# Inverse-transform pass re-pipelined: row halves as the unit of work, whole-channel input buffers held two samples deep, all column results of a sample kept on chip

A Trainium2 kernel in raw Bass, reviewed for correctness before it was run.

## The reference

~~~python
import numpy as np
import jax
import jax.numpy as jnp
def _softmax(x, axis=-1):
    return jax.nn.softmax(x, axis=axis)
def _gelu(x):
    return jax.nn.gelu(x, approximate=True)
def _silu(x):
    return jax.nn.silu(x)
def _sigmoid(x):
    return jax.nn.sigmoid(x)
def _layernorm(x, axis=-1, eps=1e-5):
    m = jnp.mean(x, axis=axis, keepdims=True)
    v = jnp.var(x, axis=axis, keepdims=True)
    return (x - m) / jnp.sqrt(v + eps)
def _scatter_add(tgt, idx, src, axis=0):
    return tgt.at[idx].add(src)
def _segment_sum(src, seg, n):
    return jax.ops.segment_sum(src, seg, n)
kernel_name = 'mk_conv_preact_d4_conv_nhwc32_b369cd'
def setup_inputs(seed: int = 0):
    np.random.seed(seed)
    _w = jnp.asarray
    def _rec_inputs():
        import jax
        import jax.numpy as jnp
        _gk = jax.random.key(seed)
        x = 0.0003368 + 1 * jax.random.normal(jax.random.fold_in(_gk, 1), (16, 224, 224, 32), jnp.float32)
        return x
    x = _rec_inputs()
    def _L0_conv_setup():
        import jax, jax.numpy as jnp
        import numpy as np
        from jax import lax
        MAX_SCALE = 4
        SCALES = [2 ** i for i in range(1, MAX_SCALE + 1)]
        EPS_K = 1e-07
        BN_EPS = 0.001
        def sample_min_max_scaling(x):
            mn = jnp.min(x, axis=(1, 2, 3), keepdims=True)
            mx = jnp.max(x, axis=(1, 2, 3), keepdims=True)
            return (x - mn) / (mx - mn + EPS_K)
        def box_sum(x, r):
            c = x.shape[-1]
            kernel = jnp.ones((r, r, 1, c), dtype=x.dtype)
            return lax.conv_general_dilated(x, kernel, window_strides=(1, 1), padding='SAME', dimension_numbers=('NHWC', 'HWIO', 'NHWC'), feature_group_count=c)
        key = jax.random.key(seed)
        B, H, W, C = (16, 224, 224, 32)
        x = jax.random.normal(key, (B, H, W, C), dtype=jnp.float32)
        return {'x': x, 'gamma': jnp.ones((C,), jnp.float32), 'beta': jnp.zeros((C,), jnp.float32), 'moving_mean': jnp.zeros((C,), jnp.float32), 'moving_var': jnp.ones((C,), jnp.float32)}
    _L0_conv_all = _L0_conv_setup()
    _L0_conv_in = {k: v for k, v in _L0_conv_all.items() if k in ('gamma', 'beta', 'moving_mean', 'moving_var', )}
    del _L0_conv_all
    def _L1_conv_setup():
        import jax, jax.numpy as jnp
        import numpy as np
        KX = 32
        KY = 32
        def dct_matrix(N):
            n = jnp.arange(N, dtype=jnp.float32)
            k = n[:, None]
            D = jnp.cos(jnp.pi * (n[None, :] + 0.5) * k / N)
            scale = jnp.where(jnp.arange(N) == 0, jnp.sqrt(1.0 / N), jnp.sqrt(2.0 / N))
            return (D * scale[:, None]).astype(jnp.float32)
        key = jax.random.key(seed)
        ks = jax.random.split(key, 5)
        B, nX, nY, dv = (16, 256, 256, 32)
        x = jax.random.normal(ks[0], (B, nX, nY, dv), dtype=jnp.float32)
        R_real = jax.random.uniform(ks[1], (KX, KY, dv, dv), dtype=jnp.float32)
        R_imag = jax.random.uniform(ks[2], (KX, KY, dv, dv), dtype=jnp.float32)
        W = jax.random.normal(ks[3], (dv, dv), dtype=jnp.float32) * (1.0 / np.sqrt(dv))
        b = jax.random.normal(ks[4], (dv,), dtype=jnp.float32) * 0.05
        return {'x': x, 'R_real': R_real, 'R_imag': R_imag, 'W': W, 'b': b}
    _L1_conv_all = _L1_conv_setup()
    _L1_conv_in = {k: v for k, v in _L1_conv_all.items() if k in ('R_real', 'R_imag', 'W', 'b', )}
    del _L1_conv_all
    def _L2_conv_setup():
        import jax, jax.numpy as jnp
        import numpy as np
        from jax import lax
        LENGTH = 7
        SIGMA = 1.5
        CHANNELS = 32
        def gaussian_kernel(length, sigma):
            axis = jnp.linspace(-(length - 1) / 2.0, (length - 1) / 2.0, length)
            g = jnp.exp(-0.5 * axis ** 2 / sigma ** 2)
            k = jnp.outer(g, g)
            return (k / jnp.sum(k)).astype(jnp.float32)
        key = jax.random.key(seed)
        kx, = jax.random.split(key, 1)
        x = jax.random.normal(kx, (8, 512, 512, CHANNELS), dtype=jnp.float32)
        k2d = gaussian_kernel(LENGTH, SIGMA)
        W = jnp.broadcast_to(k2d[:, :, None, None], (LENGTH, LENGTH, 1, CHANNELS)).astype(jnp.float32)
        b = jnp.zeros((CHANNELS,), dtype=jnp.float32)
        return {'x': x, 'W': W, 'b': b}
    _L2_conv_all = _L2_conv_setup()
    _L2_conv_in = {k: v for k, v in _L2_conv_all.items() if k in ('W', 'b', )}
    del _L2_conv_all
    def _L3_conv_setup():
        import jax, jax.numpy as jnp
        import jax.scipy.fft as jsp_fft
        import numpy as np
        B, NX, NY, DV = (4, 512, 512, 32)
        KX, KY = (64, 64)
        key = jax.random.key(seed)
        k1, k2, k3 = jax.random.split(key, 3)
        x = jax.random.normal(k1, (B, NX, NY, DV), dtype=jnp.float32)
        R_real = jax.random.uniform(k2, (DV, DV, KX, KY), dtype=jnp.float32)
        R_imag = jax.random.uniform(k3, (DV, DV, KX, KY), dtype=jnp.float32)
        return {'x': x, 'R_real': R_real, 'R_imag': R_imag}
    _L3_conv_all = _L3_conv_setup()
    _L3_conv_in = {k: v for k, v in _L3_conv_all.items() if k in ('R_real', 'R_imag', )}
    del _L3_conv_all
    return {
        "x": x,
        "L0_conv_gamma": _L0_conv_in["gamma"],
        "L0_conv_beta": _L0_conv_in["beta"],
        "L0_conv_moving_mean": _L0_conv_in["moving_mean"],
        "L0_conv_moving_var": _L0_conv_in["moving_var"],
        "L1_conv_R_real": _L1_conv_in["R_real"],
        "L1_conv_R_imag": _L1_conv_in["R_imag"],
        "L1_conv_W": _L1_conv_in["W"],
        "L1_conv_b": _L1_conv_in["b"],
        "L2_conv_W": _L2_conv_in["W"],
        "L2_conv_b": _L2_conv_in["b"],
        "L3_conv_R_real": _L3_conv_in["R_real"],
        "L3_conv_R_imag": _L3_conv_in["R_imag"],
    }
def reference(x, L0_conv_gamma, L0_conv_beta, L0_conv_moving_mean, L0_conv_moving_var, L1_conv_R_real, L1_conv_R_imag, L1_conv_W, L1_conv_b, L2_conv_W, L2_conv_b, L3_conv_R_real, L3_conv_R_imag):
    import jax
    import jax.numpy as jnp
    def _L0_conv_ref(x, gamma, beta, moving_mean, moving_var):
        import jax, jax.numpy as jnp
        import numpy as np
        from jax import lax
        MAX_SCALE = 4
        SCALES = [2 ** i for i in range(1, MAX_SCALE + 1)]
        EPS_K = 1e-07
        BN_EPS = 0.001
        def sample_min_max_scaling(x):
            mn = jnp.min(x, axis=(1, 2, 3), keepdims=True)
            mx = jnp.max(x, axis=(1, 2, 3), keepdims=True)
            return (x - mn) / (mx - mn + EPS_K)
        def box_sum(x, r):
            c = x.shape[-1]
            kernel = jnp.ones((r, r, 1, c), dtype=x.dtype)
            return lax.conv_general_dilated(x, kernel, window_strides=(1, 1), padding='SAME', dimension_numbers=('NHWC', 'HWIO', 'NHWC'), feature_group_count=c)
        x = sample_min_max_scaling(x)
        measures = jnp.stack([box_sum(x, r) for r in SCALES], axis=-1)
        log_scales = jnp.log(jnp.asarray(SCALES, dtype=x.dtype))
        log_measures = jnp.log(measures + EPS_K)
        mean_ls = jnp.mean(log_scales)
        mean_lm = jnp.mean(log_measures, axis=-1, keepdims=True)
        dls = log_scales - mean_ls
        num = jnp.sum((log_measures - mean_lm) * dls, axis=-1)
        den = jnp.sum(dls ** 2)
        alphas = num / den
        return (alphas - moving_mean) / jnp.sqrt(moving_var + BN_EPS) * gamma + beta
    def _L1_conv_ref(x, R_real, R_imag, W, b):
        import jax, jax.numpy as jnp
        import numpy as np
        KX = 32
        KY = 32
        def dct_matrix(N):
            n = jnp.arange(N, dtype=jnp.float32)
            k = n[:, None]
            D = jnp.cos(jnp.pi * (n[None, :] + 0.5) * k / N)
            scale = jnp.where(jnp.arange(N) == 0, jnp.sqrt(1.0 / N), jnp.sqrt(2.0 / N))
            return (D * scale[:, None]).astype(jnp.float32)
        B, nX, nY, dv = x.shape
        R = R_real + 1j * R_imag
        D = dct_matrix(nY)
        v = jnp.moveaxis(x, -1, -3)
        v = jnp.einsum('kn,bcxn->bcxk', D, v)
        v = jnp.fft.rfft(v, axis=-2, norm='ortho')
        vt = v[..., :KX, :KY]
        vt = jnp.einsum('ijab,ejab->eiab', R, vt)
        nXf = nX // 2 + 1
        spec = jnp.zeros((B, dv, nXf, nY), dtype=vt.dtype).at[..., :KX, :KY].set(vt)
        u = jnp.fft.irfft(spec, n=nX, axis=-2, norm='ortho')
        u = jnp.einsum('kn,bcxk->bcxn', D, u)
        v_out = jnp.moveaxis(u, -3, -1)
        w = x @ W.T + b
        return jax.nn.relu(v_out + w)
    def _L2_conv_ref(x, W, b):
        import jax, jax.numpy as jnp
        import numpy as np
        from jax import lax
        LENGTH = 7
        SIGMA = 1.5
        CHANNELS = 32
        def gaussian_kernel(length, sigma):
            axis = jnp.linspace(-(length - 1) / 2.0, (length - 1) / 2.0, length)
            g = jnp.exp(-0.5 * axis ** 2 / sigma ** 2)
            k = jnp.outer(g, g)
            return (k / jnp.sum(k)).astype(jnp.float32)
        C = x.shape[-1]
        y = lax.conv_general_dilated(x, W, window_strides=(1, 1), padding='SAME', dimension_numbers=('NHWC', 'HWIO', 'NHWC'), feature_group_count=C)
        return jax.nn.relu(y + b) * SIGMA ** 2
    def _L3_conv_ref(x, R_real, R_imag):
        import jax, jax.numpy as jnp
        import jax.scipy.fft as jsp_fft
        import numpy as np
        B, NX, NY, DV = (4, 512, 512, 32)
        KX, KY = (64, 64)
        R = R_real + 1j * R_imag
        kX, kY = R.shape[-2:]
        nX = x.shape[1]
        xt = jnp.moveaxis(x, -1, -3)
        xd = jsp_fft.dct(xt, type=2, axis=-1, norm='ortho')
        xf = jnp.fft.rfft(xd, axis=-2, norm='ortho')
        nXf, nY = xf.shape[-2:]
        xtr = xf[..., :kX, :kY]
        y = jnp.einsum('ijab,ejab->eiab', R, xtr)
        yp = jnp.pad(y, ((0, 0), (0, 0), (0, nXf - kX), (0, nY - kY)))
        yr = jnp.fft.irfft(yp, n=nX, axis=-2, norm='ortho')
        yd = jsp_fft.idct(yr, type=2, axis=-1, norm='ortho')
        return jnp.moveaxis(yd, -3, -1)
    def _gn(v, G=16, eps=1e-5):
        B_, H_, W_, C_ = v.shape
        g = v.reshape(B_, H_, W_, G, C_ // G)
        m = jnp.mean(g, axis=(1, 2, 4), keepdims=True)
        s = jnp.var(g, axis=(1, 2, 4), keepdims=True)
        return ((g - m) / jnp.sqrt(s + eps)).reshape(v.shape)
    def _ln_c(v, eps=1e-6):
        m = jnp.mean(v, axis=-1, keepdims=True)
        s = jnp.var(v, axis=-1, keepdims=True)
        return (v - m) / jnp.sqrt(s + eps)
    def _ln_t(v, eps=1e-5):
        m = jnp.mean(v, axis=-1, keepdims=True)
        s = jnp.var(v, axis=-1, keepdims=True)
        return (v - m) / jnp.sqrt(s + eps)
    def _to_tokens(v):
        B_, H_, W_, C_ = v.shape
        return v.reshape(B_, H_ * W_, C_)
    def _from_tokens(t, like):
        return t.reshape(like.shape)
    x = x + _L0_conv_ref(_gn(x), L0_conv_gamma, L0_conv_beta, L0_conv_moving_mean, L0_conv_moving_var)
    x = x + _L1_conv_ref(_gn(x), L1_conv_R_real, L1_conv_R_imag, L1_conv_W, L1_conv_b)
    x = x + _L2_conv_ref(_gn(x), L2_conv_W, L2_conv_b)
    x = x + _L3_conv_ref(_gn(x), L3_conv_R_real, L3_conv_R_imag)
    return x
_drawn_inputs = setup_inputs
def setup_inputs(seed=0):
    import zlib
    import numpy as np
    out = dict(_drawn_inputs(seed))
    spreads = {'L0_conv_gamma': (1.0, 0.2),
     'L0_conv_beta': (0.0, 0.316),
     'L0_conv_moving_mean': (0.0, 0.313),
     'L0_conv_moving_var': (1.0, 0.2),
     'L2_conv_b': (0.0, 0.425)}
    factors = {'L1_conv_b': 8.0}
    for name, (base, spread) in spreads.items():
        noise = np.random.default_rng([zlib.crc32(name.encode()), seed]).standard_normal(out[name].shape)
        drawn = base * np.exp(spread * noise) if base else spread * noise
        out[name] = jnp.asarray(drawn.astype(out[name].dtype))
    for name, factor in factors.items():
        out[name] = (out[name] * factor).astype(out[name].dtype)
    return out
~~~

## The kernel before

This version passed the check below.

Parts that the change does not touch are left out, as marked.

~~~python
import numpy as np
import concourse.bass as bass
from concourse import mybir
from contextlib import ExitStack
F32 = mybir.dt.float32
ALU = mybir.AluOpType
ACT = mybir.ActivationFunctionType
AX = mybir.AxisListType
H = 224
W = 224
C = 32
G = 16
T = 2
P = 128
ROW0 = (0, H - P)
ONCE = (slice(0, H // 2), slice(P - H // 2, P))
HALF = W // 2
CG = 4
NCG = C // CG
YQ = 28
NYQ = W // YQ
GN_EPS = 1e-5
ROWSTAT = 1.0 / (2 * H)
NP = 4
NY = W // NP
NB = 9
RB = 26
PADR = 3
ROWS2 = RB * NB + 6
ROWS3 = RB * NB
PAD = 8
WP = 240
SCALES = (16, 8, 2, 4)
LEVEL = {2: 0, 4: 1, 8: 2}
# ... lines 35 to 54 left out
class GroupStats:
    def __init__(self, sb, name, segments, count, ahead=False, rows=P):
        self.segments, self.count, self.nrows = segments, count, rows
        self.bn = sb(name + "_bn", [rows, segments, G, 6])
# ... lines 59 to 76 left out
    def dve_deviations(self, dve, steps, st, sem):
# ... lines 78 to 89 left out
        dve.scalar_tensor_tensor(out=pairs, in0=self.bn[:].rearrange("p s g v -> p (s g) v")[:, :, 2:6:3],
                                 scalar=1.0 / self.count, in1=pairs, op0=ALU.mult,
                                 op1=ALU.add).then_inc(sem, 1)
    def pe_variance(self, pe, st, once, tile_of, sem):
        for s in range(self.segments):
# ... lines 95 to 97 left out
    def dve_variance(self, dve, steps, st, sem):
        steps.done(dve.tensor_reduce(self.t1[:], st[:, C:2 * C].rearrange("p (g k) -> p g k", k=2),
                                     axis=AX.X, op=ALU.add))
        steps.settle()
        dve.tensor_scalar(self.var[:], self.t1[:], GN_EPS, None, ALU.add).then_inc(sem, 1)
    def dve_scales(self, dve, steps):
        newton(dve, steps, self.var[:], self.rs[:], self.t1[:], self.t2[:])
# ... lines 105 to 125 left out
class Scope(ExitStack):
# ... lines 127 to 129 left out
    def sb(self, name, shape, dtype=F32):
        return self.enter_context(self.nc.sbuf_tensor(self.prefix + name, shape, dtype))
    def ps(self, name, shape):
        return self.enter_context(self.nc.psum_tensor(self.prefix + name, shape, F32))
    def sem(self, name):
        return self.enter_context(self.nc.semaphore(self.prefix + name))
def pass_fractal(nc, B, d, keep):
    UN = NCG * T
    with Scope(nc, "a_") as z:
        X = z.sb("X", [P, 2, T, W, C])
        H0 = z.sb("H0", [P, WP, CG])
        Hb = z.sb("H", [P, 2, 3, WP, CG])
        L = z.sb("L", [P, 2, len(SCALES), W, CG])
        X1 = z.sb("X1", [P, 4, W, CG])
        Zs = z.sb("Zs", [YQ * CG, 2, NYQ, 2, 64])
        SO = z.sb("SO", [P, 512])
# ... lines 146 to 157 left out
        MM = z.sb("MM", [P, 2, C])
# ... lines 159 to 167 left out
        PS = z.ps("PS", [P, 8, 512])
# ... lines 169 to 195 left out
        def _(sp):
# ... lines 197 to 199 left out
            for k, name in enumerate(("gamma", "beta", "mean", "var")):
                sp.dma_start(par4[:, k, :], d[name].rearrange("(a c) -> a c", a=1).to_broadcast([P, C]))\
                  .then_inc(sem["const_in"], 16)
            def load(s, t):
                sp.dma_start(X[:, s.par, t], d["x"][s.e, ROW0[t]:ROW0[t] + P]).then_inc(x_in[s.par][t], 16)
            def finish(s, following):
# ... lines 206 to 231 left out
        def _(pool):
            pool.memset(ones2[:], 1.0)
            pool.memset(eps[:], 1e-7)
            pool.memset(H0[:], 0.0)
            pool.memset(half[:], -0.5).then_inc(sem["setup"], 1)
            pool.memset(credit[:, 0:1], 0.0).then_inc(sem["modes_out"], 1)
            pool.memset(credit[:, 1:2], 0.0).then_inc(sem["modes_stored"], 32)
            def root(stats, k):
                pool.wait_ge(sem["root_in"], k)
                pool.tensor_tensor(stats.rs[:], stats.var[:], half[:, 0:G], ALU.pow).then_inc(sem["root_out"], 1)
            pool.wait_ge(sem["setup"], 1)
            pool.wait_ge(sem["root_in"], 1)
            pool.tensor_tensor(mv[:, 1], mv[:, 0], half[:], ALU.pow).then_inc(sem["root_out"], 1)
            root(sx, 2)
            root(sx, 3)
# ... lines 247 to 256 left out
        def _(act):
# ... lines 258 to 288 left out
            def put_back(s, u):
                cg, t = divmod(u, T)
                after(act, sem["x1_ready"], U(s, u) + 1)
                act.activation(X[:, s.par, t, :, cg * CG:cg * CG + CG], X1[:, u % 4], ACT.Copy)                   .then_inc(sem["x_back"], 1)
            def keep_rows_done(s, cg):
                after(act, sem["modes_ready"], s.e * 4 + (cg // 2 - 1))
                after(act, sem["zps_ready"], s.e * NCG + (cg + 1))
                act.activation(Zs[:, cg // 2 % 2, :, cg % 2, :], PS[0:YQ * CG, 4 + cg % 2, :].rearrange("p (y q) -> p y q", q=64),
                               ACT.Copy).then_inc(sem["zev_done"], 1)
            def body(prev, cur, nxt):
                for u in range(UN):
# ... lines 300 to 315 left out
                    if prev and u == 6:
                        after(act, sem["modes_ready"], prev.e * 4 + 4)
                        after(act, sem["modes_stored"], prev.e * 32 + 32)
                        act.activation(SO[:], PS[:, 6, :], ACT.Copy).then_inc(sem["modes_out"], 1)
                    if cur and u >= 5 and u % 2 == 1:
                        keep_rows_done(cur, (u - 5) // 2)
# ... lines 322 to 328 left out
        def _(pe):
            def boxes(s, u):
                after(pe, sem["h_ready"], U(s, u) + 1)
                for j in range(4):
# ... lines 333 to 343 left out
                    last.then_inc(sem["m_ready"], 1)
            def over_rows(s, cg, part):
                after(pe, sem["x1_ready"], U(s, 2 * cg + 2))
                after(pe, sem["zev_done"], s.e * NCG + (cg - 1))
# ... lines 348 to 352 left out
                if part == 1:
                    last.then_inc(sem["zps_ready"], 1)
            def over_columns(s, j):
                after(pe, sem["zev_done"], s.e * NCG + (2 * j + 2))
                if j == 0:
# ... lines 358 to 405 left out
        def _(dve):
            steps = Steps(dve, sem["dve_step"])
            dve.wait_ge(sem["const_in"], 9 * 16)
            dve.wait_ge(sem["setup"], 1)
            dve.tensor_scalar(mv[:, 0], par4[:, 3], 0.001, None, ALU.add).then_inc(sem["root_in"], 1)
            dve.wait_ge(sem["root_in"], 1)
            dve.wait_ge(sem["root_out"], 1)
# ... lines 413 to 421 left out
            def sums(s, u, level):
# ... lines 423 to 434 left out
                else:
                    dve.tensor_tensor(h[:, 2, CG * 4:CG * 236], h[:, 1, CG * 2:CG * 234],
                                      h[:, 1, CG * 6:CG * 238], ALU.add).then_inc(sem["h_ready"], 1)
            def combine(s, u):
                after(dve, sem["ln_done"], U(s, u) * 4 + 4)
# ... lines 440 to 442 left out
                dve.scalar_tensor_tensor(out=lu[:, 0], in0=lu[:, 0], scalar=3.0, in1=lu[:, 1],
                                         op0=ALU.mult, op1=ALU.add).then_inc(sem["t_ready"], 1)
            def add(s, u):
                cg, t = divmod(u, T)
                after(dve, sem["z_ready"], U(s, u) + 1)
# ... lines 448 to 564 left out
def mix_modes(nc, name, B, pairs, d, spec, out, R, acol, bcol, groups=1):
    SC = 128
    SLOTS = SC // 4
# ... lines 568 to 570 left out
    with Scope(nc, name) as z:
        Rb = z.sb("R", [P, 2, SC, 64])
        Xb = z.sb("X", [P, 2, B, SC])
        XB = z.sb("XB", [P, 2, SC, 2, 16])
        Yb = z.sb("Y", [P, 2, SLOTS, 64])
        corr = z.sb("corr", [C, n, B])
        PS = z.ps("PS", [P, 8, 512])
# ... lines 578 to 582 left out
        def _(sp):
            def load(sc, par):
                sp.dma_start(Rb[:, par], R[:, bass.ds(sc * SC, SC), :]).then_inc(in_[par], 16)
                if parts == 1:
# ... lines 587 to 603 left out
        def _(dve):
            dve.memset(corr[:], 0.0).then_inc(step, 1)
            dve.wait_ge(step, 1)
            dve.tensor_scalar(corr[:, 0, :], bcol[0:C, :], float(W), None, ALU.mult).then_inc(step, 1)
            dve.wait_ge(step, 2)
            dve.wait_ge(blank, 1)
            def prepare(sc, par, i):
                dve.wait_ge(in_[par], i * (16 + 16 * parts) + (16 + 16 * parts))
                for h in range(2):
# ... lines 613 to 616 left out
                    last = dve.tensor_tensor(XB[rows, par, :, h, 0:B].rearrange("p m e -> p e m"), Xb[rows, par],
                                             acol[rows, :].unsqueeze(2).to_broadcast([64, B, SC]), ALU.mult)
                last.then_inc(step, 1)
                dve.wait_ge(step, i * 2 + (3 + par))
                dve.tensor_tensor(XB[0:C, par, 0, 0, 0:B], XB[0:C, par, 0, 0, 0:B],
                                  corr[:, bass.ds(sc, 1), :].squeeze(1), ALU.add).then_inc(ready, 1)
            def collect(i, par):
                after(dve, out_[par], i * 128)
                dve.wait_ge(mixed, i * 4 + (2 * par + 2))
                dve.tensor_copy(Yb[:, par, SLOTS // 2:].rearrange("p s v -> p (s v)"),
                                PS[:, 4 * par + 2:4 * par + 4, :].rearrange("p k v -> p (k v)")).then_inc(high, 1)
            def turn(i, more):
                for par in range(2):
                    if par == 0 or more:
# ... lines 631 to 657 left out
        def _(act):
            def turn(i):
                for par in range(2):
# ... lines 661 to 667 left out
                    for j in range(4):
                        for h in range(2):
                            act.dma_start(out[:, h, bass.ds((i * 2 + par) * SC + SLOTS * j, SLOTS), :],
                                          Yb[32 * j + 16 * h:32 * j + 16 * h + B, par]).then_inc(out_[par], 16)
            turn(0)
            with act.Fori(1, n // 2) as i:
                turn(i)
            for par in range(2):
                act.wait_ge(out_[par], (n // 2) * 128)
def pass_spectral(nc, B, d, keep):
    NQ = W // 16
    PAIRS = NQ // 2
    UNITS = PAIRS * T
    RING = 7
    CHUNKS = C // 4
    with Scope(nc, "c_") as z:
        XC = z.sb("XC", [P, RING, 2, 16 * C])
        XO = z.sb("XO", [P, 2, T, NP, C, NY])
        UT = z.sb("UT", [C, 16, 2, 64])
        V = z.sb("V", [P, 2, HALF, C])
        XT = z.sb("XT", [P, 2, 2, 512])
        Wbd = z.sb("Wbd", [P, P])
        Ws = z.sb("Ws", [P, 2, P])
        WT = z.sb("WT", [C, C])
# ... lines 692 to 700 left out
        PS = z.ps("PS", [P, 8, 512])
        ST = PS[:, 6, :]
# ... lines 703 to 720 left out
        def _(sp):
            for dst, src in ((Wbd, d["wbd"]), (WT, d["wt"]), (bias, d["b1"]), (Di, d["Di1"]), (Gr, d["G1"]),
                             (once, d["once1"]), (ident, d["ident"])):
                sp.dma_start(dst[:], src).then_inc(sem["const_in"], 16)
            def load(e, n):
                p, t = divmod(n, T)
                sp.dma_start(XC[:, n % RING],
                             d["x1"][e, ROW0[t]:ROW0[t] + P].rearrange("r (h q y) c -> r h q (y c)", h=2, q=PAIRS)[:, :, p])\
                  .then_inc(xin[n % RING], 16)
            def body(e, par, prev, nxt):
                if e is None:
                    return
                for n in range(UNITS):
                    sp.wait_ge(sem["f_done"], e * UNITS + (n + 1))
                    if n + RING < UNITS:
                        load(e, n + RING)
# ... lines 737 to 746 left out
        def _(pool):
            for h in range(2):
                pool.dma_start(UT[:, :, h, :], d["y1"][0, h].rearrange("(a b) v -> b a v", b=C))\
                    .then_inc(sem["ys_in"], 16)
            pool.memset(half[:], -0.5).then_inc(sem["setup"], 1)
            pool.memset(zero[:], 0.0).then_inc(sem["setup"], 1)
            pool.wait_ge(sem["setup"], 2)
            for r0, n in ((0, PADR), (PADR + H, ROWS2 - PADR - H)):
                for e in range(B):
                    pool.dma_start(d["x2"][e, r0:r0 + n].rearrange("r p c y -> r (p c y)")
                                   .rearrange("r (k v) -> (r k) v", k=8), zero[0:8 * n, :]).then_inc(sem["pads"], 16)
            def load_modes(e):
                after(pool, sem["vps_ready"], e * CHUNKS)
                for h in range(2):
                    pool.dma_start(UT[:, :, h, :], d["y1"][e, h].rearrange("(a b) v -> b a v", b=C))\
                        .then_inc(sem["ys_in"], 16)
            def root(e):
                pool.wait_ge(sem["root_in"], e + 1)
                pool.tensor_tensor(st.rs[:], st.var[:], half[:], ALU.pow).then_inc(sem["root_out"], 1)
            load_modes(1)
            load_modes(2)
# ... lines 768 to 774 left out
        def _(pe):
            def over_columns(e, k):
                if k == 0:
                    pe.wait_ge(sem["ys_ready"], e + 1)
                after(pe, sem["vev_done"], e * CHUNKS + k)
                for j in range(4):
                    for h in range(2):
                        last = pe.matmul(PS[64 * h:64 * h + 64, 7, j * HALF:j * HALF + HALF],
                                         UT[:].rearrange("b a h (q c) -> b (a h q) c", c=C)[:, :, 4 * k + j],
                                         Di[:, h * HALF:h * HALF + HALF], start=True, stop=True)
                last.then_inc(sem["vps_ready"], 1)
            def turn_x(e, n):
                pe.wait_ge(xin[n % RING], e * 32 + (16 * (n // RING) + 16))
                for h in range(2):
                    after(pe, sem["xt_done"], e * (2 * UNITS) + (2 * n - 1 + h))
# ... lines 790 to 792 left out
            def row_sums(e, par, n):
# ... lines 794 to 800 left out
                for h in range(2):
                    pe.wait_ge(sem["xt_done"], e * (2 * UNITS) + (2 * n + 1 + h))
                    for j in range(4):
                        last = pe.matmul(PS[:, bank + h, j * P:j * P + P], XT[:, n % 2, h, j * P:j * P + P], Ws[:, par],
                                         start=False, stop=(j == 3))
                last.then_inc(sem["f_ready"], 1)
            def body(e, par, prev, nxt):
                if e is None:
# ... lines 809 to 812 left out
                    return
                pe.wait_ge(sem["vev_done"], e * CHUNKS + CHUNKS)
                pe.wait_ge(sem["w_ready"], e + 1)
                for n in range(UNITS):
# ... lines 817 to 838 left out
        def _(act):
            def keep_columns(e, par, k):
                if k == 0:
                    after(act, sem["f_ready"], e * UNITS - UNITS)
                act.wait_ge(sem["vps_ready"], e * CHUNKS + (k + 1))
                act.activation(V[:, par, :, 4 * k:4 * k + 4],
                               PS[:, 7, 0:4 * HALF].rearrange("a (c y) -> a y c", c=4), ACT.Copy)\
                   .then_inc(sem["vev_done"], 1)
            def keep_x(e, n):
                after(act, sem["f_ready"], e * UNITS + (n - 1))
                for h in range(2):
                    act.wait_ge(sem["xt_ready"], e * (2 * UNITS) + (2 * n + 1 + h))
                    act.activation(XT[:, n % 2, h, :], PS[:, h, :], ACT.Copy).then_inc(sem["xt_done"], 1)
            def body(e, par, prev, nxt):
                if e is None:
# ... lines 854 to 866 left out
        def _(dve):
# ... lines 868 to 875 left out
            def modes(e):
                dve.wait_ge(sem["ys_in"], e * 32 + 32)
                dve.tensor_tensor(UT[0:1, 0, 0, 0:C], UT[0:1, 0, 0, 0:C], cst[:, bass.ds(e, 1), :].squeeze(1),
                                  ALU.add).then_inc(sem["ys_ready"], 1)
            def weights(e, par):
                after(dve, sem["f_ready"], e * UNITS - UNITS)
# ... lines 882 to 896 left out
            def body(e, par, prev, nxt):
                if e is None:
                    dve.wait_ge(sem["f_done"], prev * UNITS + UNITS)
                    for i in range(T * G):
                        last = statistics(1, i)
# ... lines 902 to 905 left out
                for n in range(UNITS):
# ... lines 907 to 909 left out
                    if n == 3 and nxt is not None:
                        modes(nxt)
                    dve.wait_ge(sem["f_ready"], e * UNITS + (n + 1))
                    for h in range(2):
                        q = p + PAIRS * h
                        for ph in range(NP):
                            last = dve.scalar_tensor_tensor(
# ... lines 917 to 920 left out
                                op0=ALU.max, op1=ALU.add)
                    last.then_inc(sem["f_done"], 1)
                    if prev is not None:
                        if n == 0:
                            dve.wait_ge(sem["f_done"], prev * UNITS + UNITS)
                        if n < 8:
                            for i in range(4 * n, 4 * n + 4):
# ... lines 928 to 939 left out
def pass_conv(nc, B, d, keep):
    R = H // 2
    NW = NB * NY
    with Scope(nc, "d_") as z:
# ... lines 944 to 948 left out
        XR = z.sb("XR", [R, 2, T, NP, CG, NY])
        XP = z.sb("XP", [R, 2, CG, T, NP, NY])
        Zs = z.sb("Zs", [HALF, 2, P * C])
        SO = z.sb("SO", [P, 2, 512])
# ... lines 953 to 962 left out
        PS = z.ps("PS", [P, 8, 512])
        ST = PS[:, 7, :]
# ... lines 965 to 971 left out
        NCONST = 5
        bands_in = [z.sem(f"bands_in{k}") for k in range(2)]
        BANDS = (0, 12, C)
# ... lines 975 to 989 left out
        def _(sp):
            def load(e, cg):
                for ph in range(NP):
                    sp.dma_start(X2[32 * ph:32 * ph + 32, cg % 4].rearrange("r b c y -> r b (c y)"),
                                 blocks[e, ph, :, :, cg * CG * NY:(cg + 1) * CG * NY]).then_inc(x2in[cg % 4], 16)
            def store(e, cg):
                for ph in range(NP):
                    rows = slice(32 * ph + PADR, 32 * ph + PADR + RB)
                    sp.dma_start(d["x3"][e, :, ph, cg * CG:cg * CG + CG, :].rearrange("(b r) c y -> r b (c y)", r=RB),
                                 X3[rows, cg % 2].rearrange("r b c y -> r b (c y)")).then_inc(x3out[cg % 2], 16)
            def body(e, prev, more):
                if e is None:
                    return
# ... lines 1003 to 1023 left out
        def _(pool):
# ... lines 1025 to 1028 left out
            with pool.Fori(0, B) as e:
                pool.wait_ge(sem["root_in"], e + 1)
                pool.tensor_tensor(st.rs[:], st.var[:], half[:], ALU.pow).then_inc(sem["root_out"], 1)
        @block.tensor
        def _(pe):
            def conv(e, c):
# ... lines 1035 to 1039 left out
                last.then_inc(sem["conv_ready"], 1)
            def over_rows(e, cg):
                pe.wait_ge(sem["xp_ready"], e * NCG + (cg + 1))
                after(pe, sem["zev_done"], e * NCG + (cg - 1))
# ... lines 1044 to 1049 left out
                last.then_inc(sem["zps_ready"], 1)
            def over_columns(e, quarter):
                if quarter == 0:
                    pe.wait_ge(sem["zev_done"], e * NCG + NCG)
# ... lines 1054 to 1059 left out
                last.then_inc(sem["modes_ready"], 1)
            def body(e, prev, more):
                for c in range(C):
                    if prev is None and c in BANDS:
# ... lines 1064 to 1085 left out
        def _(act):
# ... lines 1087 to 1099 left out
            def keep_rows_done(e, cg):
# ... lines 1101 to 1103 left out
                for yc in range(2):
                    last = act.activation(Zs[:, yc].rearrange("p (q c) -> p c q", c=C)[:, CG * cg:CG * cg + CG, :],
                                          PS[0:HALF, 2 + 2 * (cg % 2) + yc, :].rearrange("p (c q) -> p c q", c=CG),
                                          ACT.Copy)
                last.then_inc(sem["zev_done"], 1)
            def keep_modes(e, quarter):
                k = quarter % 2
                act.wait_ge(sem["modes_ready"], e * 4 + (quarter + 1))
                after(act, mst[k], e * 32 + 16 * (quarter // 2))
                act.activation(SO[:, k, :], PS[:, 6, :], ACT.Copy).then_inc(sem["modes_out"], 1)
                act.wait_ge(sem["modes_out"], e * 4 + (quarter + 1))
                act.dma_start(d["spec3"][e, :, quarter * 512:quarter * 512 + 512], SO[:, k, :]).then_inc(mst[k], 16)
            def body(e, prev, more):
                for c in range(C):
                    if prev is not None:
# ... lines 1119 to 1143 left out
        def _(dve):
# ... lines 1145 to 1156 left out
            def norm(e, c):
                cg, k = divmod(c, CG)
                if k == 0:
                    dve.wait_ge(x2in[cg % 4], e * 128 + (64 * (cg // 4) + 64))
                after(dve, sem["conv_ready"], e * C + (c - 3))
                for v, b0, b1 in ((1, 0, 1), (2, NB - 1, NB), (0, 1, NB - 1)):
                    last = dve.tensor_scalar(N2[:, c % 4, b0:b1, 1:1 + NY], X2[:, cg % 4, b0:b1, k, :],
                                             cf[:, v, 0, c:c + 1], cf[:, v, 1, c:c + 1], ALU.mult, ALU.add)
                last.then_inc(sem["n2_ready"], 1)
            def statistics(e, cg):
# ... lines 1167 to 1170 left out
                                            XP[:, cg % 2, 2 * j:2 * j + 2, t].rearrange("p c k y -> p c (k y)"))
                last.then_inc(sem["bn_read"], 1)
            def body(e, prev, more):
                for c in range(C):
                    cg, k = divmod(c, CG)
                    if prev is not None:
                        if 5 <= c <= 26 and c % 3 == 2:
                            statistics(prev, (c - 5) // 3)
                        if c == 28:
                            dve.wait_ge(sem["st_out"], prev * 3 + 1)
                            st.dve_deviations(dve, steps, ST, sem["st_in"])
                        if c == 30:
                            dve.wait_ge(sem["st_out"], prev * 3 + 2)
                            st.dve_variance(dve, steps, ST, sem["root_in"])
                        if c == 31:
                            dve.wait_ge(sem["root_out"], prev + 1)
                            st.dve_scales(dve, steps)
                            for j in range(2):
                                last = dve.tensor_copy(rows4[0:1, j].rearrange("p (q c) -> p q c", c=C),
                                                       st.row(j)[0:1].unsqueeze(1).to_broadcast([1, 4, C]))
                            last.then_inc(sem["st_in"], 1)
                    if e is None:
                        continue
                    if c + 2 < C:
                        norm(e, c + 2)
                    elif more:
                        if c + 2 == C:
                            dve.wait_ge(sem["n2_ready"], e * C + C)
                            factors(e + 1)
                        norm(e + 1, c + 2 - C)
                    if k == 0:
                        after(dve, x3out[cg % 2], e * 256 + 64 * (cg // 2))
                    dve.wait_ge(sem["relu_ready"], e * C + (c + 1))
                    dve.tensor_tensor(X3[:, cg % 2, :, k, :], Rl[:, c % 2].rearrange("p (b y) -> p b y", y=NY),
                                      X2[:, cg % 4, :, k, :], ALU.add).then_inc(sem["x3_ready"], 1)
                if prev is not None:
                    dve.wait_ge(sem["st_out"], prev * 3 + 3)
                    steps.done(dve.tensor_copy(keep.acol3[:, bass.ds(prev, 1)], ST[:, 64:65]))
                    steps.done(dve.tensor_copy(keep.bcol3[:, bass.ds(prev, 1)], ST[:, 65:66]))
            factors(0)
            norm(0, 0)
            norm(0, 1)
            turns(dve, body, steps, per_turn=keep.steps_d)
def pass_inverse(nc, B, d, keep):
    R = H // 2
    LG = 8
    NLG = C // LG
    STORES = 4
    with Scope(nc, "e_") as z:
        X3 = z.sb("X3", [R, NLG, T, NP, LG, NY])
        OUT = z.sb("OUT", [R, 2, T, W, C])
        UT = z.sb("UT", [P, 2, 32, 2, 32])
        V = z.sb("V", [P, 4, 2, W])
        Di = z.sb("Di", [P, W])
        Gr = z.sb("G", [P, T, R])
        PS = z.ps("PS", [P, 8, 512])
        names = ("const_in", "vps_ready", "vev_done", "f_ready", "f_done", "out0", "out1")
        sem = {n: z.sem(n) for n in names}
        xin = [z.sem(f"xin{k}") for k in range(NLG)]
        out_ = (sem["out0"], sem["out1"])
        ys_in = [z.sem(f"ys_in{k}") for k in range(2)]
        block = z.enter_context(nc.Block())
        @block.sync
        def _(sp):
            def load(e, lg):
                for t in range(T):
                    sp.dma_start(X3[:, lg, t], d["x3"][e, t * R:t * R + R, :, lg * LG:lg * LG + LG, :])\
                      .then_inc(xin[lg], 16)
            def load_modes(e, par):
                for h in range(2):
                    for k in range(2):
                        sp.dma_start(UT[64 * k:64 * k + 64, par, :, h, :],
                                     d["y3"][e, h].rearrange("(a b) v -> b a v", b=64)[:, :, 32 * k:32 * k + 32])\
                          .then_inc(ys_in[par], 16)
            def sample(e, par, more):
                for lg in range(NLG):
                    sp.wait_ge(sem["f_done"], e * 16 + (4 * lg + 4))
                    if more:
                        if lg == 0:
                            load_modes(e + 1, 1 - par)
                        load(e + 1, lg)
            for dst, src in ((Di, d["Di3"]), (Gr, d["G3"])):
                sp.dma_start(dst[:], src).then_inc(sem["const_in"], 16)
            load_modes(0, 0)
            for lg in range(NLG):
                load(0, lg)
            with sp.Fori(0, B // 2 - 1) as i:
                for par in range(2):
                    sample(i * 2 + par, par, True)
            for par in range(2):
                sample(B - 2 + par, par, par == 0)
        @block.tensor
        def _(pe):
            def over_columns(e16, par, cp):
                after(pe, sem["vev_done"], e16 + (cp - 1))
                for k in range(2):
                    half = slice(64 * k, 64 * k + 64)
                    last = pe.matmul(PS[:, 2 * (cp % 2) + k, 0:W],
                                     UT[half, par].rearrange("b a h (q c) -> b (a h q) c", c=C // 2)[:, :, cp],
                                     Di[half, :], start=True, stop=True)
                last.then_inc(sem["vps_ready"], 1)
            def over_rows(e16, cp):
                pe.wait_ge(sem["vev_done"], e16 + (cp + 1))
                after(pe, sem["f_done"], e16 + (cp - 1))
                for t in range(T):
                    last = pe.matmul(PS[0:R, 4 + 2 * (cp % 2) + t, 0:2 * W], Gr[:, t, :],
                                     V[:, cp % 4].rearrange("p k y -> p (k y)"),
                                     start=True, stop=True)
                last.then_inc(sem["f_ready"], 1)
            def pair(i):
                for par in range(2):
                    e16 = i * 32 + 16 * par
                    pe.wait_ge(ys_in[par], i * 64 + 64)
                    over_columns(e16, par, 0)
                    over_columns(e16, par, 1)
                    for cp in range(16):
                        if cp + 2 < 16:
                            over_columns(e16, par, cp + 2)
                        over_rows(e16, cp)
            pe.wait_ge(sem["const_in"], 32)
            pair(0)
            with pe.Fori(1, B // 2) as i:
                pair(i)
        @block.scalar
        def _(act):
            def sample(e):
                for cp in range(16):
                    act.wait_ge(sem["vps_ready"], e * 16 + (cp + 1))
                    after(act, sem["f_ready"], e * 16 + (cp - 3))
                    act.activation(V[:, cp % 4], PS[:, 2 * (cp % 2):2 * (cp % 2) + 2, 0:W], ACT.Copy).then_inc(sem["vev_done"], 1)
            sample(0)
            with act.Fori(1, B) as e:
                sample(e)
        @block.vector
        def _(dve):
            def pair(i):
                for par in range(2):
                    e16 = i * 32 + 16 * par
                    after(dve, out_[par], i * (32 * STORES))
                    for cp in range(16):
                        lg, k = divmod(cp, LG // 2)
                        if k == 0:
                            dve.wait_ge(xin[lg], i * 64 + (32 * par + 32))
                        dve.wait_ge(sem["f_ready"], e16 + (cp + 1))
                        for t in range(T):
                            for c in range(2):
                                last = dve.tensor_tensor(
                                    OUT[:, par, t, :, 2 * cp + c].rearrange("p (y k) -> p k y", k=NP),
                                    PS[0:R, 4 + 2 * (cp % 2) + t, c * W:c * W + W].rearrange("p (k y) -> p k y", k=NP),
                                    X3[:, lg, t, :, 2 * k + c, :], ALU.add)
                        last.then_inc(sem["f_done"], 1)
            pair(0)
            with dve.Fori(1, B // 2) as i:
                pair(i)
        @block.gpsimd
        def _(pool):
            with pool.Fori(0, B // 2) as i:
                for par in range(2):
                    pool.wait_ge(sem["f_done"], i * 32 + (16 * par + 16))
                    for t in range(T):
                        for y0 in range(0, W, W // STORES):
                            pool.dma_start(d["out"][i * 2 + par, t * R:t * R + R, y0:y0 + W // STORES, :],
                                           OUT[:, par, t, y0:y0 + W // STORES, :]).then_inc(out_[par], 16)
            for par in range(2):
                pool.wait_ge(out_[par], (B // 2) * 32 * STORES)
def tables():
    f = np.float64
    x = np.arange(H)
    rows = np.stack([ROW0[t] + np.arange(P) for t in range(T)])
    counts = np.zeros((T, P))
    for t in range(T):
        counts[t, ONCE[t]] = 1
    t = {}
    k = np.arange(P)[:, None]
    m = np.arange(P)[None, :]
    t["band"] = np.stack([(k >= m - (s // 2 - 1)) & (k <= m + s // 2) for s in SCALES], 1)
    for name, n in (("1", 32), ("3", 64)):
        hn = n // 2
        a = np.array([h * hn + ap for ap in range(hn) for h in range(2)], f)
        ang = 2 * np.pi * rows[:, :, None] * a / H
        fw = np.stack([np.cos(ang), -np.sin(ang)], -1).reshape(T, P, 2 * n) / np.sqrt(H)
        t["F" + name] = (fw * counts[:, :, None]).transpose(1, 0, 2)
        angs = 2 * np.pi * np.arange(H)[:, None] * a / H
        if name == "3":
            t["F3all"] = (np.stack([np.cos(angs), -np.sin(angs)], -1).reshape(T, H // 2, 2 * n)
                          / np.sqrt(H)).transpose(1, 0, 2)
        b = np.arange(n)[:, None]
        D = np.cos(np.pi * (x[None, :] + 0.5) * b / W) * np.where(b == 0, np.sqrt(1.0 / W), np.sqrt(2.0 / W))
        t["D" + name] = D.T.reshape(2, HALF, n).transpose(1, 0, 2)
        t["Di" + name] = D
        out_rows = rows if name == "1" else np.arange(H).reshape(T, H // 2)
        ang = 2 * np.pi * a[:, None, None] * out_rows[None] / H
        w = np.where(a == 0, 1.0, 2.0)[:, None, None] / np.sqrt(H)
        inv = np.stack([w * np.cos(ang), -w * np.sin(ang) * (a != 0)[:, None, None]], 1)
        t["G" + name] = inv.reshape(2 * n, T, -1)
    bd = np.zeros((NYQ, YQ, CG, CG, 32))
    for c in range(CG):
        bd[:, :, c, c, :] = t["Di1"].T.reshape(NYQ, YQ, 32)
    t["D1bd"] = bd.reshape(NYQ, YQ * CG, CG * 32).transpose(1, 0, 2)
    del t["D1"]
    by_phase = np.arange(W).reshape(NY, NP).T.reshape(-1)
    t["D3"] = t["Di3"].T[by_phase].reshape(2, HALF, 64).transpose(1, 0, 2)
    t["Di3"] = t["Di3"][:, by_phase]
    t["Di3"] = np.concatenate([t["Di3"]] * 2, 0)
    t["G1"] = np.concatenate([t["G1"]] * 2, 0)
    t["F3"] = t["F3all"]
    del t["F3all"]
    block = np.arange(NB)[None, :] * RB - PADR + np.tile(np.arange(32), NP)[:, None]
    t["inside"] = ((block >= 0) & (block < H))[:, [0, NB - 1]]
    t["rowstat"] = np.full((H // 2, 1, P), ROWSTAT)
    once = np.broadcast_to(counts.T[:, :, None] * ROWSTAT, (P, T, P))
    t["once1"] = once
    t["ident"] = np.eye(P)
    return {key: np.ascontiguousarray(v, dtype=np.float32) for key, v in t.items()}
def mixing(Rr, Ri):
    n = Rr.shape[2]
    m = Rr.shape[3]
    re, im = (np.asarray(r).reshape(C, C, 2, n // 2, m).transpose(2, 1, 3, 4, 0) for r in (Rr, Ri))
    out = np.stack([np.concatenate([re, im], -1), np.concatenate([im, re], -1)], 1)
    return np.ascontiguousarray(out.reshape(P, n // 2 * m, 2 * C))
def in_pairs(table):
    p, m, v = table.shape
    return np.ascontiguousarray(table.reshape(p, m, 2, C // 2, 2).transpose(0, 1, 4, 2, 3).reshape(p, m, v))
class Keep:
    pass
def program(nc, B, d):
    with Scope(nc, "k_") as z:
        keep = Keep()
        keep.steps_a, keep.steps_c, keep.steps_d = 234, 11, 14
# ... lines 1400 to 1409 left out
def kernel(x, L0_conv_gamma, L0_conv_beta, L0_conv_moving_mean, L0_conv_moving_var, L1_conv_R_real, L1_conv_R_imag,
           L1_conv_W, L1_conv_b, L2_conv_W, L2_conv_b, L3_conv_R_real, L3_conv_R_imag):
    import concourse.bacc as bacc
    from concourse.bass_utils import run_bass_kernel_spmd
    B = x.shape[0]
# ... lines 1415 to 1428 left out
    w2 = np.asarray(L2_conv_W)[:, :, 0, :]
    bands = np.zeros((NP, 32, C, 3, NP, 32), np.float32)
    for dx in range(7):
        m = np.arange(3, 3 + RB)
        for pin in range(NP):
            for pout in range(NP):
                for s in range(3):
                    dy = 4 * (s - 1) + pin - pout + 3
                    if 0 <= dy < 7:
                        bands[pin, m + dx - 3, :, s, pout, m] = w2[dx, dy][None]
    arrays["bands"] = bands.reshape(P, -1)
    nc = bacc.Bacc("TRN2", target_bir_lowering=False, num_devices=1, dynamic_dma_scratch_size=4096)
    d = {}
    for name, a in arrays.items():
        d[name] = nc.dram_tensor("in_" + name, a.shape, mybir.dt.from_np(a.dtype), kind="ExternalInput").ap()
    for name, shape in (("x1", (B, H, W, C)), ("x2", (B, ROWS2, NP, C, NY)), ("x3", (B, ROWS3, NP, C, NY)),
                        ("spec1", (B, 16, P, 32)), ("y1", (B, 2, 512, 64)), ("spec3", (B, P, 2048)), ("y3", (B, 2, 2048, 64))):
        d[name] = nc.dram_tensor("tmp_" + name, shape, F32).ap()
    d["out"] = nc.dram_tensor("out", (B, H, W, C), F32, kind="ExternalOutput").ap()
# ... lines 1448 to 1451 left out
~~~

## The change

The final inverse pass now treats each half of the rows (`t`) as its own stage. X3 is double buffered by sample and loaded a half at a time. OUT holds one slot per half, so one half can be stored while the other is computed. V keeps all 16 channel pairs of a sample, so both row halves reuse them, and the column matmuls for the next sample are interleaved with the row matmuls of the current one. The row products rotate over four PSUM banks, one matmul per step, counted by the shared index `step(e, t, cp)`.

~~~diff
--- before.py
+++ after.py
@@ -1212,128 +1212,134 @@
             norm(0, 1)
             turns(dve, body, steps, per_turn=keep.steps_d)
 def pass_inverse(nc, B, d, keep):
     R = H // 2
-    LG = 8
-    NLG = C // LG
+    CP = C // 2
     STORES = 4
+    PARTS = 2
     with Scope(nc, "e_") as z:
-        X3 = z.sb("X3", [R, NLG, T, NP, LG, NY])
-        OUT = z.sb("OUT", [R, 2, T, W, C])
+        X3 = z.sb("X3", [R, 2, T, NP, C, NY])
+        OUT = z.sb("OUT", [R, T, W, C])
         UT = z.sb("UT", [P, 2, 32, 2, 32])
-        V = z.sb("V", [P, 4, 2, W])
+        V = z.sb("V", [P, CP, 2, W])
         Di = z.sb("Di", [P, W])
         Gr = z.sb("G", [P, T, R])
         PS = z.ps("PS", [P, 8, 512])
         names = ("const_in", "vps_ready", "vev_done", "f_ready", "f_done", "out0", "out1")
         sem = {n: z.sem(n) for n in names}
-        xin = [z.sem(f"xin{k}") for k in range(NLG)]
+        xin = [[z.sem(f"xin{k}{t}") for t in range(T)] for k in range(2)]
         out_ = (sem["out0"], sem["out1"])
         ys_in = [z.sem(f"ys_in{k}") for k in range(2)]
         block = z.enter_context(nc.Block())
+        def step(e, t, cp):
+            return e * (T * CP) + (t * CP + cp)
         @block.sync
         def _(sp):
-            def load(e, lg):
-                for t in range(T):
-                    sp.dma_start(X3[:, lg, t], d["x3"][e, t * R:t * R + R, :, lg * LG:lg * LG + LG, :])\
-                      .then_inc(xin[lg], 16)
+            def load(e, par, t):
+                n = NP // PARTS
+                for k in range(PARTS):
+                    sp.dma_start(X3[:, par, t, n * k:n * k + n], d["x3"][e, t * R:t * R + R, n * k:n * k + n])\
+                      .then_inc(xin[par][t], 16)
             def load_modes(e, par):
                 for h in range(2):
                     for k in range(2):
                         sp.dma_start(UT[64 * k:64 * k + 64, par, :, h, :],
                                      d["y3"][e, h].rearrange("(a b) v -> b a v", b=64)[:, :, 32 * k:32 * k + 32])\
                           .then_inc(ys_in[par], 16)
-            def sample(e, par, more):
-                for lg in range(NLG):
-                    sp.wait_ge(sem["f_done"], e * 16 + (4 * lg + 4))
-                    if more:
-                        if lg == 0:
-                            load_modes(e + 1, 1 - par)
-                        load(e + 1, lg)
             for dst, src in ((Di, d["Di3"]), (Gr, d["G3"])):
                 sp.dma_start(dst[:], src).then_inc(sem["const_in"], 16)
             load_modes(0, 0)
-            for lg in range(NLG):
-                load(0, lg)
+            for t in range(T):
+                load(0, 0, t)
+            load_modes(1, 1)
+            for t in range(T):
+                load(1, 1, t)
             with sp.Fori(0, B // 2 - 1) as i:
                 for par in range(2):
-                    sample(i * 2 + par, par, True)
-            for par in range(2):
-                sample(B - 2 + par, par, par == 0)
+                    e = i * 2 + par
+                    sp.wait_ge(sem["f_done"], step(e, 0, CP))
+                    load(e + 2, par, 0)
+                    sp.wait_ge(sem["vps_ready"], e * CP + CP)
+                    load_modes(e + 2, par)
+                    sp.wait_ge(sem["f_done"], step(e, 1, CP))
+                    load(e + 2, par, 1)
         @block.tensor
         def _(pe):
-            def over_columns(e16, par, cp):
-                after(pe, sem["vev_done"], e16 + (cp - 1))
+            def over_columns(e, par, cp):
+                after(pe, sem["vev_done"], e * CP + (cp - 1))
                 for k in range(2):
                     half = slice(64 * k, 64 * k + 64)
                     last = pe.matmul(PS[:, 2 * (cp % 2) + k, 0:W],
-                                     UT[half, par].rearrange("b a h (q c) -> b (a h q) c", c=C // 2)[:, :, cp],
+                                     UT[half, par].rearrange("b a h (q c) -> b (a h q) c", c=CP)[:, :, cp],
                                      Di[half, :], start=True, stop=True)
                 last.then_inc(sem["vps_ready"], 1)
-            def over_rows(e16, cp):
-                pe.wait_ge(sem["vev_done"], e16 + (cp + 1))
-                after(pe, sem["f_done"], e16 + (cp - 1))
-                for t in range(T):
-                    last = pe.matmul(PS[0:R, 4 + 2 * (cp % 2) + t, 0:2 * W], Gr[:, t, :],
-                                     V[:, cp % 4].rearrange("p k y -> p (k y)"),
-                                     start=True, stop=True)
-                last.then_inc(sem["f_ready"], 1)
-            def pair(i):
-                for par in range(2):
-                    e16 = i * 32 + 16 * par
-                    pe.wait_ge(ys_in[par], i * 64 + 64)
-                    over_columns(e16, par, 0)
-                    over_columns(e16, par, 1)
-                    for cp in range(16):
-                        if cp + 2 < 16:
-                            over_columns(e16, par, cp + 2)
-                        over_rows(e16, cp)
+            def over_rows(e, t, cp):
+                pe.wait_ge(sem["vev_done"], e * CP + (cp + 1))
+                after(pe, sem["f_done"], step(e, t, cp - 3))
+                pe.matmul(PS[0:R, 4 + cp % 4, 0:2 * W], Gr[:, t, :], V[:, cp].rearrange("p k y -> p (k y)"),
+                          start=True, stop=True).then_inc(sem["f_ready"], 1)
+            def sample(i, par, more=True):
+                e = i * 2 + par
+                for cp in range(CP):
+                    if cp % 2 == 0:
+                        over_columns(e, par, CP // 2 + cp // 2)
+                    over_rows(e, 0, cp)
+                if more:
+                    pe.wait_ge(ys_in[1 - par], (i + par) * 64 + 64)
+                for cp in range(CP):
+                    over_rows(e, 1, cp)
+                    if cp % 2 == 1 and more:
+                        over_columns(e + 1, 1 - par, cp // 2)
             pe.wait_ge(sem["const_in"], 32)
-            pair(0)
-            with pe.Fori(1, B // 2) as i:
-                pair(i)
+            pe.wait_ge(ys_in[0], 64)
+            for cp in range(CP // 2):
+                over_columns(0, 0, cp)
+            sample(0, 0)
+            sample(0, 1)
+            with pe.Fori(1, B // 2 - 1) as i:
+                sample(i, 0)
+                sample(i, 1)
+            sample(B // 2 - 1, 0)
+            sample(B // 2 - 1, 1, more=False)
         @block.scalar
         def _(act):
             def sample(e):
-                for cp in range(16):
-                    act.wait_ge(sem["vps_ready"], e * 16 + (cp + 1))
-                    after(act, sem["f_ready"], e * 16 + (cp - 3))
-                    act.activation(V[:, cp % 4], PS[:, 2 * (cp % 2):2 * (cp % 2) + 2, 0:W], ACT.Copy).then_inc(sem["vev_done"], 1)
+                for cp in range(CP):
+                    act.wait_ge(sem["vps_ready"], e * CP + (cp + 1))
+                    after(act, sem["f_ready"], step(e, -1, cp + 1))
+                    act.activation(V[:, cp], PS[:, 2 * (cp % 2):2 * (cp % 2) + 2, 0:W], ACT.Copy).then_inc(sem["vev_done"], 1)
             sample(0)
             with act.Fori(1, B) as e:
                 sample(e)
         @block.vector
         def _(dve):
             def pair(i):
                 for par in range(2):
-                    e16 = i * 32 + 16 * par
-                    after(dve, out_[par], i * (32 * STORES))
-                    for cp in range(16):
-                        lg, k = divmod(cp, LG // 2)
-                        if k == 0:
-                            dve.wait_ge(xin[lg], i * 64 + (32 * par + 32))
-                        dve.wait_ge(sem["f_ready"], e16 + (cp + 1))
-                        for t in range(T):
+                    e = i * 2 + par
+                    for t in range(T):
+                        after(dve, out_[t], e * (16 * STORES))
+                        dve.wait_ge(xin[par][t], i * (16 * PARTS) + 16 * PARTS)
+                        for cp in range(CP):
+                            dve.wait_ge(sem["f_ready"], step(e, t, cp + 1))
                             for c in range(2):
                                 last = dve.tensor_tensor(
-                                    OUT[:, par, t, :, 2 * cp + c].rearrange("p (y k) -> p k y", k=NP),
-                                    PS[0:R, 4 + 2 * (cp % 2) + t, c * W:c * W + W].rearrange("p (k y) -> p k y", k=NP),
-                                    X3[:, lg, t, :, 2 * k + c, :], ALU.add)
-                        last.then_inc(sem["f_done"], 1)
+                                    OUT[:, t, :, 2 * cp + c].rearrange("p (y k) -> p k y", k=NP),
+                                    PS[0:R, 4 + cp % 4, c * W:c * W + W].rearrange("p (k y) -> p k y", k=NP),
+                                    X3[:, par, t, :, 2 * cp + c, :], ALU.add)
+                            last.then_inc(sem["f_done"], 1)
             pair(0)
             with dve.Fori(1, B // 2) as i:
                 pair(i)
         @block.gpsimd
         def _(pool):
-            with pool.Fori(0, B // 2) as i:
-                for par in range(2):
-                    pool.wait_ge(sem["f_done"], i * 32 + (16 * par + 16))
-                    for t in range(T):
-                        for y0 in range(0, W, W // STORES):
-                            pool.dma_start(d["out"][i * 2 + par, t * R:t * R + R, y0:y0 + W // STORES, :],
-                                           OUT[:, par, t, y0:y0 + W // STORES, :]).then_inc(out_[par], 16)
-            for par in range(2):
-                pool.wait_ge(out_[par], (B // 2) * 32 * STORES)
+            with pool.Fori(0, B) as e:
+                for t in range(T):
+                    pool.wait_ge(sem["f_done"], step(e, t, CP))
+                    for y0 in range(0, W, W // STORES):
+                        pool.dma_start(d["out"][e, t * R:t * R + R, y0:y0 + W // STORES, :],
+                                       OUT[:, t, y0:y0 + W // STORES, :]).then_inc(out_[t], 16)
+            for t in range(T):
+                pool.wait_ge(out_[t], B * 16 * STORES)
 def tables():
     f = np.float64
     x = np.arange(H)
     rows = np.stack([ROW0[t] + np.arange(P) for t in range(T)])
~~~

## The check

The check is the build for the chip, then a run in the instruction-level simulator with its race detector on. The run must end, and the outputs must be finite and agree with the reference within bounds. The ways it can end:

A. it passes
B. a data race: two accesses to the same memory (SBUF, PSUM or DRAM) that nothing orders, a PSUM bank conflict among them
C. a semaphore race: a wait that different increments can meet, or an increment or clear that is not ordered with a wait and can change what the wait sees
D. deadlock or hang: instructions wait on each other for ever, whether the build finds the cycle, the simulator stops, or the run times out
E. NaN or inf turns up in an output or on the way
F. wrong values: finite, but they differ from the reference by more than the check allows
G. a read of memory that was never written or still holds another tile's data, or an access out of bounds
H. the build refuses the kernel: no space, an operand or instruction that the hardware rules do not allow, or a check of the builder such as low-precision accumulation
I. the chip stops the program with an error

## The review, before the run

Constants: B=16, T=2, CP=16, so `step` is 32e+16t+cp. PE issues `over_rows` and DVE consumes in that order, so `f_ready` and `f_done` both follow it.

**PSUM banks 4–7.** PE writes bank `4 + cp % 4` and DVE reads it after `f_ready >= step(e, t, cp + 1)`. The previous user of the bank is four steps back, and its completion makes `f_done` equal step−3. That is `after(pe, sem["f_done"], step(e, t, cp - 3))`. CP is a multiple of 4, so the rotation carries across `t` and across samples. An output of 448 fp32 fits one bank.

**PSUM banks 0–3.** Column `cp` reuses the bank pair of `cp-2`, and the wait is `e * CP + (cp - 1)`. For cp=0 of the next sample it needs 16e+15, which is the copy of cp=14. This is right.

**V.** ACT overwrites `V[:, cp]` after `step(e, -1, cp + 1)` = 32(e−1)+16+cp+1. That is exactly the completion of `over_rows(e-1, 1, cp)`, the last reader. For e=0 the value is at most 0, the case `after` already had to skip in the old version.

**PE order and deadlock.**
- Columns 0–7 of a sample are issued in the previous sample's second half, and 8–15 at even cp of its first half.
- At row cp the columns issued reach 8+cp//2, which is at least cp, up to 15 at cp=15.
- `over_columns(e+1, 7)` at cp=15 needs ACT through column 5 of e+1. That needs `over_rows(e,1,5)`, already issued.
- `over_columns(e, 15)` at cp=14 needs column 13, issued at cp=10.
- No cycle found.

**UT.** `load_modes(e + 2, par)` follows `vps_ready >= e*CP+CP`, when all column matmuls of e are complete. PE waits `(i + par) * 64 + 64`. For par=0 that is load i of parity 1; for par=1 it is load i+1 of parity 0. Each parity gets 8 loads of 64, 512 in all, and the last waits ask for 512. The final sample uses `more=False`.

**X3.** `load(e + 2, par, t)` follows `f_done` at step(e,t,16), after the last DVE read. The semaphore is per parity and half, 32 per load, with the wait at 32i+32. The next load cannot start before DVE has passed that wait, so no foreign increment can meet it. SP covers e=0..13, hence samples 2..15, plus two in the prologue.

**OUT.** Each (e,t) store adds 64 to `out_[t]`. DVE waits `e * 64` before rewriting the half, and Pool stores after `step(e, t, CP)`. The final wait is 16·64=1024, the full count.

**Loop bounds.** PE peels i=0 and i=7 around `Fori(1, 7)`, and ACT and DVE peel the first trip. Each engine covers all 16 samples.

**Indices.** The old channel 8·lg+2k+c equals 2cp+c. The load slices `n * k:n * k + n` cover all four phases. Arithmetic and precision are unchanged. No leftover use of `LG`, `NLG` or `e16` remains.

**SBUF, the least trusted place.**
- X3 114688, OUT 57344, UT 16384, V 28672, Di and G 1792: 218880 bytes, against 197376 before.
- The Trainium skill's SBUF page gives 224 KiB active, less the descriptor scratch. `dynamic_dma_scratch_size=4096` should leave 225280, so about 6400 bytes remain for the `k_` scope.
- Its allocation lines are not shown. The uses that appear are per-sample columns such as `keep.acol3`, at 64 bytes each. Even one per-sample table of 2·C values (4096 bytes) would fit.
- A 208 KiB limit would refuse the kernel, but the explicit scratch argument suggests otherwise.

Semaphore count stays 13.

Chances: A 0.86, B 0.03, C 0.02, D 0.02, E 0.005, F 0.015, G 0.01, H 0.035, I 0.005.

Forecast: A

## The result

The version passed the check. It also gave the right result on a Trainium2 chip.

## Which parts matter

Each of these was run through the same check:

- the change without its part at lines 1297 to 1300 (from `for cp in range(16):`) of the kernel before: deadlocked ("DeadlockException: Deadlock detected! / simulate(): machine quiescent with 53 timeline(s) still parked — deadlock: /   core 0 I-17081: parked on DeviceAcquire { device: Engine { engine: PE, component: WAIT_STAGE }, role: OTHER, parts: DeviceParts { mask: 65535, mode: 0 } }")

## Why

The check passed, so build, ordering and values all held together. The change was also run with one part put back in its old form, and that run bears on the coupling between ACT's copies and PE's prologue.

**ACT's copy into V (the part that was run).** The lines left out are the body of ACT's `sample`. The new PE code first runs a prologue, `for cp in range(CP // 2):` with `over_columns(0, 0, cp)`, and only after it `sample(0, 0)`, where `over_rows` first increments `f_ready`.
- With the old lines, ACT at e=0, cp=4 waits for `f_ready` to reach 0·16+(4−3)=1.
- PE's prologue column 6 waits for `vev_done` to reach 6−1=5, which is the copy of column 4.
- Column 6 stands before `over_rows(0, 0, 0)` in PE's code, so PE waits for ACT and ACT waits for a row product behind the parked column.

The simulator reported "Deadlock detected!" with a timeline parked on PE's wait stage, which agrees. The numbered instruction in the message is not tied to a trip here.

The new wait, `after(act, sem["f_ready"], step(e, -1, cp + 1))`, is cp−15 at e=0, never positive, so the prologue can run. For e≥1 it is 32(e−1)+16+cp+1, the completion of `over_rows(e-1, 1, cp)`, the last reader of `V[:, cp]`. For e≥1 that read also stands before column `cp` of sample e in PE's program, so the wait on `vps_ready` already follows it where PE's matmuls complete in program order; whether the `f_ready` wait is needed besides was not run. The old lines also write `V[:, cp % 4]`, so slots 4 to 15 would stay unwritten; the deadlock came first.

**PE order in the steady state.** Before `over_rows(e, 0, cp)`, columns up to 8+cp//2 are issued. At cp=15 that is exactly 15, issued one step earlier. Issuing them a few steps later would put `over_rows` ahead of the column it waits for (not run).

**PSUM.** Row products use bank `4 + cp % 4`, and `after(pe, sem["f_done"], step(e, t, cp - 3))` asks for the DVE read four steps back. Since CP is a multiple of 4, the rotation continues across `t` and `e`. `cp - 4` would let PE write a bank that DVE may still be reading (not run); the Trainium skill's PSUM page describes that as a collision error.

**UT and X3.** `load_modes(e + 2, par)` follows `vps_ready` at `e * CP + CP`, after all column matmuls of that sample. `load(e + 2, par, t)` follows `f_done` at `step(e, t, CP)` with t=0 or 1, after the last DVE read of that half. The same waits keep the loads of two samples from sharing one semaphore in flight.

**OUT.** There is now one slot per half. DVE rewrites it after `after(dve, out_[t], e * (16 * STORES))`, which is 64 per sample and matches four stores of 16.

**Space.** The buffers of this pass take 218880 bytes per partition, against 197376 before. The Trainium skill's SBUF page gives about 208 KiB (212992 bytes) as usable after a 16 KiB scratch. The build accepted more, with `dynamic_dma_scratch_size=4096` in the kernel. The remaining margin is not shown, because the `k_` allocations are left out.

The evidence does not settle which single waits of the new version are necessary; only ACT's part was put back to its old form. Nor does it show whether the change is faster.

## On a chip

The result states that this version also gave the right result on a Trainium2 chip, so values on the device were confirmed there. A simulator pass alone leaves real timing open, such as when DMA completions arrive relative to the engines. Nothing shown says how many chip runs were made, or how fast they were.

## The review in hindsight

The forecast was right. The step that the extra run bears on was working out ACT's wait as "32(e−1)+16+cp+1" and matching it to the last reader of `V[:, cp]`, together with the note that at e=0 the value is at most 0. That line is the one whose old form deadlocked.

There is one real gap. The review says "Columns 0–7 of a sample are issued in the previous sample's second half", which is not true of sample 0. Its columns 0–7 come from the prologue, before any row product. The review does not walk the prologue against ACT's copies, although the facts needed for it stood in its paragraphs on PSUM banks 0–3 and on V: column 7 needs the copy of column 5, and no copy at e=0 waits for `f_ready`. The run without ACT's part deadlocked, and by the code the cycle lies in this prologue.

Placing the least trust in SBUF space was reasonable, since the figure exceeds 208 KiB. The inference from the scratch argument was borne out by the build.

## What to carry to other kernels

When a producer is moved ahead of its consumer in one engine's program, walk the prologue separately from the steady state, and check that no wait the prologue depends on, in its own engine or another, needs an increment that stands behind the prologue. Here a ring of four with its old wait could not feed a prologue of eight columns, and the run deadlocked. When a semaphore's count per sample changes, from 16 to 32 for `f_ready` here, recheck every wait on it and the depth of the buffer it guards together.
